# Where the per-chunk side work (layer outputs, xa copy, sums over d) sits among the product groups

A Trainium2 kernel in raw Bass, reviewed for correctness before it was run.

## The reference

~~~python
import numpy as np
import jax
import jax.numpy as jnp
def _softmax(x, axis=-1):
    return jax.nn.softmax(x, axis=axis)
def _gelu(x):
    return jax.nn.gelu(x, approximate=True)
def _silu(x):
    return jax.nn.silu(x)
def _sigmoid(x):
    return jax.nn.sigmoid(x)
def _layernorm(x, axis=-1, eps=1e-05):
    m = jnp.mean(x, axis=axis, keepdims=True)
    v = jnp.var(x, axis=axis, keepdims=True)
    return (x - m) / jnp.sqrt(v + eps)
def _scatter_add(tgt, idx, src, axis=0):
    return tgt.at[idx].add(src)
def _segment_sum(src, seg, n):
    return jax.ops.segment_sum(src, seg, n)
kernel_name = 'mk_dlrm_tower_d1_rec_r8_4e9ac8'
def setup_inputs(seed: int=0):
    np.random.seed(seed)
    _w = jnp.asarray
    def _rec_inputs():
        import jax
        import jax.numpy as jnp
        _tk = jax.random.key(seed)
        dense_ctx = jax.random.normal(jax.random.fold_in(_tk, 190), (2048, 16), jnp.float32)
        ids = jnp.stack([jax.random.randint(jax.random.fold_in(_tk, 200 + f), (2048,), 0, v, jnp.int32) for f, v in enumerate([1250, 1250, 12500, 1250, 125000, 1000, 1250, 1250, 125000, 1250, 1250, 1250, 1000, 1250, 1250, 12500, 1000, 12500, 1250, 12500, 1250, 1250, 12500, 1250, 12500, 125000, 12500, 125000, 125000, 1000, 12500, 1250, 1000, 1250, 125000, 12500, 1000, 1250, 1250])], axis=1)
        tbl_0 = 0.05 * jax.random.normal(jax.random.fold_in(_tk, 500 + 0), (1250, 16), jnp.float32)
        tbl_1 = 0.05 * jax.random.normal(jax.random.fold_in(_tk, 500 + 1), (1250, 16), jnp.float32)
        tbl_2 = 0.05 * jax.random.normal(jax.random.fold_in(_tk, 500 + 2), (12500, 16), jnp.float32)
        tbl_3 = 0.05 * jax.random.normal(jax.random.fold_in(_tk, 500 + 3), (1250, 16), jnp.float32)
        tbl_4 = 0.05 * jax.random.normal(jax.random.fold_in(_tk, 500 + 4), (125000, 16), jnp.float32)
        tbl_5 = 0.05 * jax.random.normal(jax.random.fold_in(_tk, 500 + 5), (1000, 16), jnp.float32)
        tbl_6 = 0.05 * jax.random.normal(jax.random.fold_in(_tk, 500 + 6), (1250, 16), jnp.float32)
        tbl_7 = 0.05 * jax.random.normal(jax.random.fold_in(_tk, 500 + 7), (1250, 16), jnp.float32)
        tbl_8 = 0.05 * jax.random.normal(jax.random.fold_in(_tk, 500 + 8), (125000, 16), jnp.float32)
        tbl_9 = 0.05 * jax.random.normal(jax.random.fold_in(_tk, 500 + 9), (1250, 16), jnp.float32)
        tbl_10 = 0.05 * jax.random.normal(jax.random.fold_in(_tk, 500 + 10), (1250, 16), jnp.float32)
        tbl_11 = 0.05 * jax.random.normal(jax.random.fold_in(_tk, 500 + 11), (1250, 16), jnp.float32)
        tbl_12 = 0.05 * jax.random.normal(jax.random.fold_in(_tk, 500 + 12), (1000, 16), jnp.float32)
        tbl_13 = 0.05 * jax.random.normal(jax.random.fold_in(_tk, 500 + 13), (1250, 16), jnp.float32)
        tbl_14 = 0.05 * jax.random.normal(jax.random.fold_in(_tk, 500 + 14), (1250, 16), jnp.float32)
        tbl_15 = 0.05 * jax.random.normal(jax.random.fold_in(_tk, 500 + 15), (12500, 16), jnp.float32)
        tbl_16 = 0.05 * jax.random.normal(jax.random.fold_in(_tk, 500 + 16), (1000, 16), jnp.float32)
        tbl_17 = 0.05 * jax.random.normal(jax.random.fold_in(_tk, 500 + 17), (12500, 16), jnp.float32)
        tbl_18 = 0.05 * jax.random.normal(jax.random.fold_in(_tk, 500 + 18), (1250, 16), jnp.float32)
        tbl_19 = 0.05 * jax.random.normal(jax.random.fold_in(_tk, 500 + 19), (12500, 16), jnp.float32)
        tbl_20 = 0.05 * jax.random.normal(jax.random.fold_in(_tk, 500 + 20), (1250, 16), jnp.float32)
        tbl_21 = 0.05 * jax.random.normal(jax.random.fold_in(_tk, 500 + 21), (1250, 16), jnp.float32)
        tbl_22 = 0.05 * jax.random.normal(jax.random.fold_in(_tk, 500 + 22), (12500, 16), jnp.float32)
        tbl_23 = 0.05 * jax.random.normal(jax.random.fold_in(_tk, 500 + 23), (1250, 16), jnp.float32)
        tbl_24 = 0.05 * jax.random.normal(jax.random.fold_in(_tk, 500 + 24), (12500, 16), jnp.float32)
        tbl_25 = 0.05 * jax.random.normal(jax.random.fold_in(_tk, 500 + 25), (125000, 16), jnp.float32)
        tbl_26 = 0.05 * jax.random.normal(jax.random.fold_in(_tk, 500 + 26), (12500, 16), jnp.float32)
        tbl_27 = 0.05 * jax.random.normal(jax.random.fold_in(_tk, 500 + 27), (125000, 16), jnp.float32)
        tbl_28 = 0.05 * jax.random.normal(jax.random.fold_in(_tk, 500 + 28), (125000, 16), jnp.float32)
        tbl_29 = 0.05 * jax.random.normal(jax.random.fold_in(_tk, 500 + 29), (1000, 16), jnp.float32)
        tbl_30 = 0.05 * jax.random.normal(jax.random.fold_in(_tk, 500 + 30), (12500, 16), jnp.float32)
        tbl_31 = 0.05 * jax.random.normal(jax.random.fold_in(_tk, 500 + 31), (1250, 16), jnp.float32)
        tbl_32 = 0.05 * jax.random.normal(jax.random.fold_in(_tk, 500 + 32), (1000, 16), jnp.float32)
        tbl_33 = 0.05 * jax.random.normal(jax.random.fold_in(_tk, 500 + 33), (1250, 16), jnp.float32)
        tbl_34 = 0.05 * jax.random.normal(jax.random.fold_in(_tk, 500 + 34), (125000, 16), jnp.float32)
        tbl_35 = 0.05 * jax.random.normal(jax.random.fold_in(_tk, 500 + 35), (12500, 16), jnp.float32)
        tbl_36 = 0.05 * jax.random.normal(jax.random.fold_in(_tk, 500 + 36), (1000, 16), jnp.float32)
        tbl_37 = 0.05 * jax.random.normal(jax.random.fold_in(_tk, 500 + 37), (1250, 16), jnp.float32)
        tbl_38 = 0.05 * jax.random.normal(jax.random.fold_in(_tk, 500 + 38), (1250, 16), jnp.float32)
        _rk = jax.random.fold_in(_tk, 7)
        W_top1 = 0.0606339 * jax.random.normal(jax.random.fold_in(_tk, 801), (272, 512), jnp.float32)
        W_top2 = 0.0441942 * jax.random.normal(jax.random.fold_in(_tk, 802), (512, 256), jnp.float32)
        W_top3 = 0.0625 * jax.random.normal(jax.random.fold_in(_tk, 803), (256, 1), jnp.float32)
        b_top1 = jnp.zeros((512,), jnp.float32)
        b_top2 = jnp.zeros((256,), jnp.float32)
        return (dense_ctx, ids, tbl_0, tbl_1, tbl_2, tbl_3, tbl_4, tbl_5, tbl_6, tbl_7, tbl_8, tbl_9, tbl_10, tbl_11, tbl_12, tbl_13, tbl_14, tbl_15, tbl_16, tbl_17, tbl_18, tbl_19, tbl_20, tbl_21, tbl_22, tbl_23, tbl_24, tbl_25, tbl_26, tbl_27, tbl_28, tbl_29, tbl_30, tbl_31, tbl_32, tbl_33, tbl_34, tbl_35, tbl_36, tbl_37, tbl_38, W_top1, b_top1, W_top2, b_top2, W_top3)
    dense_ctx, ids, tbl_0, tbl_1, tbl_2, tbl_3, tbl_4, tbl_5, tbl_6, tbl_7, tbl_8, tbl_9, tbl_10, tbl_11, tbl_12, tbl_13, tbl_14, tbl_15, tbl_16, tbl_17, tbl_18, tbl_19, tbl_20, tbl_21, tbl_22, tbl_23, tbl_24, tbl_25, tbl_26, tbl_27, tbl_28, tbl_29, tbl_30, tbl_31, tbl_32, tbl_33, tbl_34, tbl_35, tbl_36, tbl_37, tbl_38, W_top1, b_top1, W_top2, b_top2, W_top3 = _rec_inputs()
    def _L0_rec_setup():
        import jax, jax.numpy as jnp
        import numpy as np
        B, F0, D = (256, 39, 16)
        LAYER_SIZES = [128, 128, 128]
        key = jax.random.key(seed)
        ks = jax.random.split(key, 1 + 2 * len(LAYER_SIZES))
        inputs = jax.random.normal(ks[0], (B, F0, D), dtype=jnp.float32)
        out = {'inputs': inputs}
        field_nums = [F0]
        for i, size in enumerate(LAYER_SIZES):
            fk = field_nums[-1]
            fan_in = F0 * fk
            scale = np.sqrt(2.0 / (fan_in + size)).astype(np.float32)
            out[f'w{i}'] = jax.random.normal(ks[1 + 2 * i], (F0, fk, size), dtype=jnp.float32) * scale
            out[f'b{i}'] = jnp.zeros((size,), dtype=jnp.float32)
            field_nums.append(size // 2)
        return out
    _L0_rec_all = _L0_rec_setup()
    _L0_rec_in = {k: v for k, v in _L0_rec_all.items() if k in ('w0', 'w1', 'w2', 'b0', 'b1', 'b2')}
    del _L0_rec_all
    return {'dense_ctx': dense_ctx, 'ids': ids, 'tbl_0': tbl_0, 'tbl_1': tbl_1, 'tbl_2': tbl_2, 'tbl_3': tbl_3, 'tbl_4': tbl_4, 'tbl_5': tbl_5, 'tbl_6': tbl_6, 'tbl_7': tbl_7, 'tbl_8': tbl_8, 'tbl_9': tbl_9, 'tbl_10': tbl_10, 'tbl_11': tbl_11, 'tbl_12': tbl_12, 'tbl_13': tbl_13, 'tbl_14': tbl_14, 'tbl_15': tbl_15, 'tbl_16': tbl_16, 'tbl_17': tbl_17, 'tbl_18': tbl_18, 'tbl_19': tbl_19, 'tbl_20': tbl_20, 'tbl_21': tbl_21, 'tbl_22': tbl_22, 'tbl_23': tbl_23, 'tbl_24': tbl_24, 'tbl_25': tbl_25, 'tbl_26': tbl_26, 'tbl_27': tbl_27, 'tbl_28': tbl_28, 'tbl_29': tbl_29, 'tbl_30': tbl_30, 'tbl_31': tbl_31, 'tbl_32': tbl_32, 'tbl_33': tbl_33, 'tbl_34': tbl_34, 'tbl_35': tbl_35, 'tbl_36': tbl_36, 'tbl_37': tbl_37, 'tbl_38': tbl_38, 'W_top1': W_top1, 'b_top1': b_top1, 'W_top2': W_top2, 'b_top2': b_top2, 'W_top3': W_top3, 'L0_rec_w0': _L0_rec_in['w0'], 'L0_rec_w1': _L0_rec_in['w1'], 'L0_rec_w2': _L0_rec_in['w2'], 'L0_rec_b0': _L0_rec_in['b0'], 'L0_rec_b1': _L0_rec_in['b1'], 'L0_rec_b2': _L0_rec_in['b2']}
def reference(dense_ctx, ids, tbl_0, tbl_1, tbl_2, tbl_3, tbl_4, tbl_5, tbl_6, tbl_7, tbl_8, tbl_9, tbl_10, tbl_11, tbl_12, tbl_13, tbl_14, tbl_15, tbl_16, tbl_17, tbl_18, tbl_19, tbl_20, tbl_21, tbl_22, tbl_23, tbl_24, tbl_25, tbl_26, tbl_27, tbl_28, tbl_29, tbl_30, tbl_31, tbl_32, tbl_33, tbl_34, tbl_35, tbl_36, tbl_37, tbl_38, W_top1, b_top1, W_top2, b_top2, W_top3, L0_rec_w0, L0_rec_w1, L0_rec_w2, L0_rec_b0, L0_rec_b1, L0_rec_b2):
    import jax
    import jax.numpy as jnp
    def _L0_rec_ref(inputs, w0, w1, w2, b0, b1, b2):
        import jax, jax.numpy as jnp
        import numpy as np
        B, F0, D = (256, 39, 16)
        LAYER_SIZES = [128, 128, 128]
        x0 = inputs
        xk = inputs
        params = [(w0, b0), (w1, b1), (w2, b2)]
        n_layers = len(params)
        direct = []
        for idx, (W, b) in enumerate(params):
            z = jnp.einsum('bhd,bkd,hks->bsd', x0, xk, W) + b[None, :, None]
            z = jax.nn.relu(z)
            if idx != n_layers - 1:
                half = z.shape[1] // 2
                xk = z[:, :half, :]
                direct.append(z[:, half:, :])
            else:
                direct.append(z)
        logit = jnp.sum(jnp.concatenate(direct, axis=1), axis=-1)
        return logit
    e = jnp.stack([tbl_0[ids[:, 0]], tbl_1[ids[:, 1]], tbl_2[ids[:, 2]], tbl_3[ids[:, 3]], tbl_4[ids[:, 4]], tbl_5[ids[:, 5]], tbl_6[ids[:, 6]], tbl_7[ids[:, 7]], tbl_8[ids[:, 8]], tbl_9[ids[:, 9]], tbl_10[ids[:, 10]], tbl_11[ids[:, 11]], tbl_12[ids[:, 12]], tbl_13[ids[:, 13]], tbl_14[ids[:, 14]], tbl_15[ids[:, 15]], tbl_16[ids[:, 16]], tbl_17[ids[:, 17]], tbl_18[ids[:, 18]], tbl_19[ids[:, 19]], tbl_20[ids[:, 20]], tbl_21[ids[:, 21]], tbl_22[ids[:, 22]], tbl_23[ids[:, 23]], tbl_24[ids[:, 24]], tbl_25[ids[:, 25]], tbl_26[ids[:, 26]], tbl_27[ids[:, 27]], tbl_28[ids[:, 28]], tbl_29[ids[:, 29]], tbl_30[ids[:, 30]], tbl_31[ids[:, 31]], tbl_32[ids[:, 32]], tbl_33[ids[:, 33]], tbl_34[ids[:, 34]], tbl_35[ids[:, 35]], tbl_36[ids[:, 36]], tbl_37[ids[:, 37]], tbl_38[ids[:, 38]]], axis=1)
    z = _L0_rec_ref(e, L0_rec_w0, L0_rec_w1, L0_rec_w2, L0_rec_b0, L0_rec_b1, L0_rec_b2)
    z = z.reshape(z.shape[0], -1)
    h = jnp.concatenate([z, dense_ctx], axis=1)
    h = jnp.maximum(h @ W_top1 + b_top1, 0.0)
    h = jnp.maximum(h @ W_top2 + b_top2, 0.0)
    y = h @ W_top3
    return y
_drawn_inputs = setup_inputs
def setup_inputs(seed=0):
    import zlib
    import numpy as np
    out = dict(_drawn_inputs(seed))
    spreads = {'b_top1': (0.0, 2.0),
     'b_top2': (0.0, 2.0),
     'L0_rec_b0': (0.0, 0.339),
     'L0_rec_b1': (0.0, 0.527),
     'L0_rec_b2': (0.0, 0.8)}
    factors = {'tbl_0': 8.0,
     'tbl_1': 8.0,
     'tbl_2': 8.0,
     'tbl_3': 8.0,
     'tbl_4': 8.0,
     'tbl_5': 8.0,
     'tbl_6': 8.0,
     'tbl_7': 8.0,
     'tbl_8': 8.0,
     'tbl_9': 8.0,
     'tbl_10': 8.0,
     'tbl_11': 8.0,
     'tbl_12': 8.0,
     'tbl_13': 8.0,
     'tbl_14': 8.0,
     'tbl_15': 8.0,
     'tbl_16': 8.0,
     'tbl_17': 8.0,
     'tbl_18': 8.0,
     'tbl_19': 8.0,
     'tbl_20': 8.0,
     'tbl_21': 8.0,
     'tbl_22': 8.0,
     'tbl_23': 8.0,
     'tbl_24': 8.0,
     'tbl_25': 8.0,
     'tbl_26': 8.0,
     'tbl_27': 8.0,
     'tbl_28': 8.0,
     'tbl_29': 8.0,
     'tbl_30': 8.0,
     'tbl_31': 8.0,
     'tbl_32': 8.0,
     'tbl_33': 8.0,
     'tbl_34': 8.0,
     'tbl_35': 8.0,
     'tbl_36': 8.0,
     'tbl_37': 8.0,
     'tbl_38': 8.0,
     'L0_rec_w0': 8.0,
     'L0_rec_w1': 6.25,
     'L0_rec_w2': 4.662,
     'dense_ctx': 8.0}
    for name, (base, spread) in spreads.items():
        noise = np.random.default_rng([zlib.crc32(name.encode()), seed]).standard_normal(out[name].shape)
        drawn = base * np.exp(spread * noise) if base else spread * noise
        out[name] = jnp.asarray(drawn.astype(out[name].dtype))
    for name, factor in factors.items():
        out[name] = (out[name] * factor).astype(out[name].dtype)
    return out
~~~

## The kernel before

This version passed the check below.

~~~python
from contextlib import ExitStack
import concourse.bass as bass
import concourse.mybir as mybir
import numpy as np
B, F, D = 2048, 39, 16
S, H = 128, 64
N = B * D
CB = 32
CN = CB * D
CHUNKS = B // CB
GB = 128
GATHERS = B // GB
PER_GATHER = GB // CB
SHIFTS = (F + 1) // 2
JT = 3
T0 = -(-SHIFTS // JT)
LAST0 = (SHIFTS - JT * (T0 - 1)) * F
XROWS = F + SHIFTS - 1
TK = -(-F // 2)
PAIR = 2
WHOLE, BY_POOL, BY_DVE = "whole", "low parts by GpSimd", "low parts by VectorE"
KINDS = {
    0: [BY_POOL, BY_DVE, BY_POOL, WHOLE],
    1: [WHOLE, BY_POOL, BY_DVE, BY_POOL, WHOLE, BY_POOL, WHOLE, BY_DVE, BY_POOL, WHOLE],
}
KINDS[2] = KINDS[1]
WHOLE_SLOTS, POOL_SLOTS, SPLIT_SLOTS = 3, 2, 5
AFTER, OUT2, XA, OUT0 = 5, 3, 2, 3
T1, T2 = 512, 256
CTX = 16
MB = 512
STAGED = {0: 0, 1: T0, 2: T0 + TK}
TURNED = T0 + 2 * TK
ALL_TILES = TURNED + T0
class Group:
    def __init__(self, stage, chunk, g, counts):
        total = T0 if stage == 0 else TK
        self.stage, self.chunk, self.g, self.kind = stage, chunk, g, KINDS[stage][g]
        self.tiles = range(PAIR * g, min(PAIR * (g + 1), total))
        self.ends_layer = self.tiles[-1] == total - 1
        self.rows = 128 if stage else (LAST0 if self.ends_layer else JT * F)
        self.split = self.kind != WHOLE
        self.n = counts["all"]
        self.k = counts["split"]
        self.of_kind = counts[self.kind]
        counts["all"] += 1
        counts["split"] += self.split
        counts[self.kind] += 1
        self.slot = self.of_kind % {WHOLE: WHOLE_SLOTS, BY_POOL: POOL_SLOTS, BY_DVE: 1}[self.kind]
        self.split_slot = self.k % SPLIT_SLOTS
def plan():
    counts = dict.fromkeys(("all", "split", WHOLE, BY_POOL, BY_DVE), 0)
    order = [(0, 0)]
    for c in range(CHUNKS):
        order += [(1, c)] + [(0, c + 1)] * (c + 1 < CHUNKS) + [(2, c)]
    return {(stage, c): [Group(stage, c, g, counts) for g in range(len(KINDS[stage]))]
            for stage, c in order}
PLAN = plan()
EVERY = [g for gs in PLAN.values() for g in gs]
SPLITS = [g for g in EVERY if g.split]
WHOLES = [g for g in EVERY if not g.split]
LIKE = 2
PER = {"all": sum(map(len, KINDS.values())),
       "split": sum(k != WHOLE for ks in KINDS.values() for k in ks),
       BY_POOL: sum(k == BY_POOL for ks in KINDS.values() for k in ks),
       BY_DVE: sum(k == BY_DVE for ks in KINDS.values() for k in ks)}
assert (PER["all"] - PER["split"]) % WHOLE_SLOTS == 0
assert PER[BY_POOL] % POOL_SLOTS == 0 and PER["split"] % SPLIT_SLOTS == 0
WHOLE_TILE, SPLIT_TILE = {}, {}
for _stage in range(3):
    for _group in PLAN[_stage, 0]:
        for _t in _group.tiles:
            _to = SPLIT_TILE if _group.split else WHOLE_TILE
            _to[_stage, _t] = len(_to)
def tower(nc, tables, ids, ctx_t, staged, wt1, wt1c, wt2, cols, out):
    f32, f32r, i32 = mybir.dt.float32, mybir.dt.float32r, mybir.dt.int32
    ALU, ACT, AX = mybir.AluOpType, mybir.ActivationFunctionType, mybir.AxisListType
    x0_dram = nc.dram_tensor("x0_rows", (XROWS, N), f32, kind="Internal").ap()
    feats_dram = nc.dram_tensor("feats_all", (128, 2, B), f32, kind="Internal").ap()
    with ExitStack() as stack:
        def sb(name, shape, dt=f32):
            return stack.enter_context(nc.sbuf_tensor(name, shape, dt))
        def bank(name, banks=1):
            return stack.enter_context(nc.psum_tensor(name, [128, banks * 512], f32))
        def sem(name):
            return stack.enter_context(nc.semaphore(name))
        w_whole = sb("w_whole", [128, len(WHOLE_TILE), S])
        w_high = sb("w_high", [128, len(SPLIT_TILE), S], f32r)
        w_low = sb("w_low", [128, len(SPLIT_TILE), S], f32r)
        cols_sb = sb("cols_sb", [128, 3 + T1 // 128 + 2 * (T2 // 128)])
        bias = [cols_sb[:, i:i + 1] for i in range(3)]
        bt1 = [cols_sb[:, 3 + i:4 + i] for i in range(4)]
        bt2 = [cols_sb[:, 7 + i:8 + i] for i in range(2)]
        wt3 = [cols_sb[:, 9 + i:10 + i] for i in range(2)]
        ids_sb = [sb(f"ids{i}", [GB, F], i32) for i in range(2)]
        rows_sb = [sb(f"rows{i}", [GB, F * D]) for i in range(2)]
        xh = [sb(f"xh{i}", [128, TK, CN]) for i in range(2)]
        xa = sb("xa", [JT * F, CN])
        xb = sb("xb", [JT * F, T0, CN])
        prod_whole = sb("prod_whole", [128, WHOLE_SLOTS, PAIR, CN])
        prod_pool = sb("prod_pool", [128, POOL_SLOTS, PAIR, CN])
        high = sb("high", [128, SPLIT_SLOTS, PAIR, CN], f32r)
        low = sb("low", [128, SPLIT_SLOTS, PAIR, CN], f32r)
        direct = sb("direct", [128, CN])
        last = sb("last", [128, CN])
        chunk_feats = [sb(f"chunk_feats{i}", [128, 2, CB]) for i in range(2)]
        stage_sb = xh[1][:, :, :].rearrange("p t n -> p (t n)")[:, 0:ALL_TILES * S].rearrange(
            "p (t s) -> p t s", s=S)
        flat = xh[0][:, :, :].rearrange("p t n -> p (t n)")
        n1, n2 = T1 // 128, T2 // 128
        wt1_sb = flat[:, 0:2 * T1].rearrange("p (i n) -> p i n", n=T1)
        wt2_sb = flat[:, 1024:1024 + n1 * T2].rearrange("p (i n) -> p i n", n=T2)
        wt1c_sb = flat[0:CTX, 2048:2048 + T1]
        ctx_sb = flat[0:CTX, 2560:2560 + B]
        feats = flat[:, 4608:4608 + 2 * B].rearrange("p (i b) -> p i b", b=B)
        h1 = xh[1][:, 0:n1, :]
        h2 = xh[1][:, n1:n1 + n2, :]
        y_sb = xh[1][0:1, 8:8 + B // MB, :]
        z = [bank(f"z{i}") for i in range(3)]
        xk = [bank("x1"), bank("x2")]
        xa_ps = bank("xa_ps")
        prod_dve = bank("prod_dve", PAIR)
        prod_dve_v = prod_dve[:, :].rearrange("p (i n) -> p i n", n=CN)
        mlp = [prod_dve[:, 0:512], prod_dve[:, 512:1024], xa_ps[:, :]]
        staged_loaded = sem("staged_loaded")
        cols_loaded = sem("cols_loaded")
        mlp_loaded = sem("mlp_loaded")
        w0_summed = sem("w0_summed")
        w_rounded = sem("w_rounded")
        w_ready = sem("w_ready")
        pads_cleared = sem("pads_cleared")
        ids_loaded = [sem(f"ids_loaded{i}") for i in range(2)]
        gather_begun = sem("gather_begun")
        gathered = [sem(f"gathered{i}") for i in range(2)]
        stored = [sem(f"stored{i}") for i in range(2)]
        xh_loaded = [sem(f"xh_loaded{i}") for i in range(2)]
        x0_loaded = sem("x0_loaded")
        xa_copied = sem("xa_copied")
        products_ready = sem("products_ready")
        high_ready = sem("high_ready")
        low_by_pool = sem("low_by_pool")
        low_by_dve = sem("low_by_dve")
        products_used = sem("products_used")
        relu_done = [sem(f"relu{i}_done") for i in range(3)]
        direct_summed = sem("direct_summed")
        feats_stored = [sem(f"feats_stored{i}") for i in range(2)]
        feats_loaded = [sem(f"feats_loaded{i}") for i in range(B // MB)]
        last_summed = sem("last_summed")
        hidden1_done = sem("hidden1_done")
        hidden1_relu = sem("hidden1_relu")
        hidden2_done = sem("hidden2_done")
        hidden2_relu = sem("hidden2_relu")
        y_done = sem("y_done")
        y_copied = sem("y_copied")
        y_stored = sem("y_stored")
        def groups(stage, c):
            return PLAN[stage, c if isinstance(c, int) else LIKE + (stage == 0)]
        def count(c, group, value, per):
            if isinstance(c, int):
                return value
            return (c - group.chunk) * PER[per] + value
        def wait_count(engine, semaphore, c, group, value, per):
            if value > 0:
                engine.wait_ge(semaphore, count(c, group, value, per))
        def wait_made(engine, stage, c):
            group = groups(stage, c)[-1]
            wait_count(engine, products_ready, c, group, group.n + 1, "all")
        def over_chunks(engine, step):
            step(0, 0)
            step(1, 1)
            with engine.Fori(1, CHUNKS // 2 - 1) as i:
                step(2 * i, 0)
                step(2 * i + 1, 1)
            step(CHUNKS - 2, 0)
            step(CHUNKS - 1, 1)
        block = stack.enter_context(nc.Block())
        @block.sync
        def _(sp):
            def load_ids(t, p):
                sp.dma_start(ids_sb[p][:, :], ids[bass.ds(t * GB, GB), :]).then_inc(ids_loaded[p], 16)
            def store_rows(t, p, uses):
                sp.wait_ge(gathered[p], uses * F * 16)
                src = rows_sb[p][:, :].rearrange("b (f d) -> b f d", d=D)
                dst = x0_dram.rearrange("f (b d) -> b f d", d=D)[bass.ds(t * GB, GB), :, :]
                sp.dma_start(dst[:, 0:F, :], src).then_inc(stored[p], 16)
                sp.dma_start(dst[:, F:XROWS, :], src[:, 0:XROWS - F, :]).then_inc(stored[p], 16)
            def load_pairs(c):
                col = x0_dram[:, bass.ds(c * CN, CN)]
                for jj in range(JT):
                    n = (SHIFTS - jj + JT - 1) // JT
                    at = slice(jj * F, (jj + 1) * F)
                    sp.dma_start(xa[at, :], col[0:F, :]).then_inc(x0_loaded, 16)
                    step = col.ap[0][0]
                    shifted = bass.AP(tensor=col.tensor, offset=col.offset + jj * step,
                                      ap=[[step, F], [JT * step, n], [1, CN]])
                    sp.dma_start(xb[at, 0:n, :], shifted).then_inc(x0_loaded, 16)
            def load_fields(c, p):
                col = x0_dram[:, bass.ds(c * CN, CN)]
                step = col.ap[0][0]
                for hh in range(2):
                    n = (F + 1 - hh) // 2
                    spread = bass.AP(tensor=col.tensor, offset=col.offset + hh * step,
                                     ap=[[0, H], [2 * step, n], [1, CN]])
                    sp.dma_start(xh[p][hh * H:(hh + 1) * H, 0:n, :], spread).then_inc(xh_loaded[p], 16)
            def store_feats(c, p):
                sp.wait_ge(direct_summed, c + 1)
                sp.wait_ge(last_summed, c + 1)
                sp.dma_start(feats_dram[:, :, bass.ds(c * CB, CB)],
                             chunk_feats[p][:, :, :]).then_inc(feats_stored[p], 16)
            def block_of_chunks(t, p, uses, first=False, next_ids=True, next_rows=True):
                sp.wait_ge(stored[p], uses * 32)
                for q in range(PER_GATHER):
                    c = PER_GATHER * t + q
                    if not (first and q == 0):
                        wait_made(sp, 0, c - 1)
                    load_pairs(c)
                    if not (first and q < 2):
                        wait_made(sp, 2, c - 2)
                    elif q == 1:
                        sp.wait_ge(pads_cleared, 2)
                    load_fields(c, q % 2)
                    if not (first and q < 3):
                        store_feats(c - 3, (q + 1) % 2)
                    if q == 0 and next_ids:
                        sp.wait_ge(gathered[p], uses * F * 16)
                        load_ids(t + 2, p)
                if next_rows:
                    store_rows(t + 1, 1 - p, uses if p == 0 else uses + 1)
            load_ids(0, 0)
            load_ids(1, 1)
            sp.dma_start(stage_sb, staged).then_inc(staged_loaded, 16)
            sp.dma_start(cols_sb[:, :], cols).then_inc(cols_loaded, 16)
            store_rows(0, 0, 1)
            block_of_chunks(0, 0, 1, first=True)
            block_of_chunks(1, 1, 1)
            with sp.Fori(1, GATHERS // 2 - 1) as i:
                block_of_chunks(2 * i, 0, i + 1)
                block_of_chunks(2 * i + 1, 1, i + 1)
            block_of_chunks(GATHERS - 2, 0, GATHERS // 2, next_ids=False)
            block_of_chunks(GATHERS - 1, 1, GATHERS // 2, next_ids=False, next_rows=False)
            wait_made(sp, 2, CHUNKS - 2)
            for dst, src in ((wt1_sb, wt1), (wt2_sb, wt2), (wt1c_sb, wt1c), (ctx_sb, ctx_t)):
                sp.dma_start(dst, src).then_inc(mlp_loaded, 16)
            for c in range(CHUNKS - 3, CHUNKS):
                store_feats(c, c % 2)
            for p in range(2):
                sp.wait_ge(feats_stored[p], 16 * CHUNKS // 2)
            for m in range(B // MB):
                at = slice(m * MB, (m + 1) * MB)
                sp.dma_start(feats[:, :, at], feats_dram[:, :, at]).then_inc(feats_loaded[m], 16)
            sp.wait_ge(y_copied, B // MB)
            sp.dma_start(out.rearrange("(m b) o -> o m b", b=MB), y_sb).then_inc(y_stored, 16)
            sp.wait_ge(y_stored, 16)
        @block.gpsimd
        def _(pool):
            def begin_gather(p, uses, first=False):
                pool.wait_ge(ids_loaded[p], uses * 16)
                if not first:
                    pool.wait_ge(stored[p], (uses - 1) * 32)
                pool.sem_inc(gather_begun, 1)
            def gather(p, f):
                pool.indirect_dma_start(
                    rows_sb[p][:, f * D:(f + 1) * D], None, tables[f],
                    bass.IndirectOffsetOnAxis(ap=ids_sb[p][:, f:f + 1], axis=0),
                ).then_inc(gathered[p], 16)
            def chunk(c, p=None, fields=()):
                fields = list(fields)
                stages = [(1, c), (0, c + 1), (2, c)]
                if isinstance(c, int) and c == CHUNKS - 1:
                    stages.pop(1)
                mine = [(g, at) for s, at in stages for g in groups(s, at) if g.kind == BY_POOL]
                for i, (g, at) in enumerate(mine):
                    low_parts(g, at)
                    share = -(-len(fields) // (len(mine) - i))
                    for _ in range(share):
                        gather(p, fields.pop(0))
            def low_parts(g, c):
                wait_count(pool, high_ready, c, g, g.k + 1, "split")
                n = len(g.tiles)
                pool.tensor_tensor(
                    low[0:g.rows, g.split_slot, 0:n, :], prod_pool[0:g.rows, g.slot, 0:n, :],
                    high[0:g.rows, g.split_slot, 0:n, :].bitcast(f32), ALU.subtract,
                ).then_inc(low_by_pool, 1)
            pool.memset(xh[0][H:128, TK - 1, :], 0.0).then_inc(pads_cleared, 1)
            begin_gather(0, 1, True)
            for f in range(F):
                gather(0, f)
            pool.wait_ge(w_ready, 1)
            pool.memset(xh[1][H:128, TK - 1, :], 0.0).then_inc(pads_cleared, 1)
            pool.wait_ge(pads_cleared, 2)
            begin_gather(1, 1, True)
            for g in groups(0, 0):
                if g.kind == BY_POOL:
                    low_parts(g, 0)
            half = (F + 1) // 2
            chunk(0, 1, range(half))
            chunk(1, 1, range(half, F))
            quarters = [range(F * q // PER_GATHER, F * (q + 1) // PER_GATHER) for q in range(PER_GATHER)]
            with pool.Fori(0, GATHERS // 2 - 1) as i:
                for p in range(2):
                    begin_gather(p, i + 2)
                    for q in range(PER_GATHER):
                        chunk(i * (2 * PER_GATHER) + (2 + PER_GATHER * p + q), p, quarters[q])
            for c in range(2 + PER_GATHER * (GATHERS - 2), CHUNKS):
                chunk(c)
        @block.vector
        def _(dve):
            def low_parts(g, c):
                wait_count(dve, high_ready, c, g, g.k + 1, "split")
                n = len(g.tiles)
                dve.tensor_tensor(
                    low[0:g.rows, g.split_slot, 0:n, :], prod_dve_v[0:g.rows, 0:n, :],
                    high[0:g.rows, g.split_slot, 0:n, :].bitcast(f32), ALU.subtract,
                ).then_inc(low_by_dve, 1)
            def products(stage, c, spread, shared, after=None):
                owed = None
                for g in groups(stage, c):
                    if g.kind == WHOLE:
                        into = prod_whole[:, g.slot, :, :]
                        if g.of_kind >= WHOLE_SLOTS:
                            wait_count(dve, products_used, c, g,
                                       WHOLES[g.of_kind - WHOLE_SLOTS].n + 1, "all")
                    elif g.kind == BY_POOL:
                        into = prod_pool[:, g.slot, :, :]
                        wait_count(dve, low_by_pool, c, g, g.of_kind - POOL_SLOTS + 1, BY_POOL)
                    else:
                        into = prod_dve_v
                        wait_count(dve, low_by_dve, c, g, g.of_kind, BY_DVE)
                    n = len(g.tiles)
                    t = slice(g.tiles[0], g.tiles[0] + n)
                    dve.tensor_tensor(
                        into[0:g.rows, 0:n, :], spread[0:g.rows, t, :],
                        shared[0:g.rows, :].unsqueeze(1).broadcast_to([g.rows, n, CN]), ALU.mult,
                    ).then_inc(products_ready, 1)
                    if owed:
                        low_parts(owed, c)
                    owed = g if g.kind == BY_DVE else None
                    if g.g == AFTER and after:
                        after()
                assert not owed
            def sum_over_d(into, src, done):
                dve.tensor_reduce(into, src[:, :].rearrange("p (b d) -> p b d", d=D),
                                  axis=AX.X, op=ALU.add).then_inc(done, 1)
            def sum_last(c, p):
                dve.wait_ge(relu_done[2], c + 1)
                sum_over_d(chunk_feats[p][:, 1, :], last, last_summed)
            def sum_direct(c, p):
                dve.wait_ge(relu_done[1], 3 * c + 3)
                if not isinstance(c, int) or c >= 2:
                    dve.wait_ge(feats_stored[p], 8 * (c - p))
                sum_over_d(chunk_feats[p][:, 0, :], direct, direct_summed)
            def layer0(c):
                dve.wait_ge(x0_loaded, (c + 1) * 2 * JT * 16)
                dve.wait_ge(xa_copied, c + 1)
                products(0, c, xb, xa_ps)
            def chunk(c, p):
                dve.wait_ge(xh_loaded[p], 16 * (c - p) + 32)
                dve.wait_ge(relu_done[0], 3 * c + 2)
                begun = isinstance(c, int) and c == 0
                products(1, c, xh[p], xk[0], None if begun else lambda: sum_last(c - 1, 1 - p))
                if not (isinstance(c, int) and c == CHUNKS - 1):
                    layer0(c + 1)
                dve.wait_ge(relu_done[1], 3 * c + 2)
                products(2, c, xh[p], xk[1], lambda: sum_direct(c, p))
            dve.wait_ge(staged_loaded, 16)
            dve.tensor_tensor(stage_sb[:, 0:T0, :], stage_sb[:, 0:T0, :],
                              stage_sb[:, TURNED:TURNED + T0, :], ALU.add).then_inc(w0_summed, 1)
            dve.wait_ge(w0_summed, 1)
            firsts = [g for stage in range(3) for g in PLAN[stage, 0]]
            def weight_tiles(g):
                n = len(g.tiles)
                to = (SPLIT_TILE if g.split else WHOLE_TILE)[g.stage, g.tiles[0]]
                at = STAGED[g.stage] + g.tiles[0]
                return slice(to, to + n), stage_sb[:, at:at + n, :]
            for g in firsts:
                to, src = weight_tiles(g)
                dve.tensor_copy((w_high if g.split else w_whole)[:, to, :], src).then_inc(w_rounded, 1)
            dve.wait_ge(w_rounded, len(firsts))
            for g in firsts:
                if g.split:
                    to, src = weight_tiles(g)
                    last_low = dve.tensor_tensor(w_low[:, to, :], src, w_high[:, to, :].bitcast(f32),
                                                 ALU.subtract)
            last_low.then_inc(w_ready, 1)
            dve.wait_ge(pads_cleared, 1)
            layer0(0)
            over_chunks(dve, chunk)
            sum_last(CHUNKS - 1, 1)
            for m in range(B // MB):
                dve.wait_ge(y_done, m + 1)
                dve.tensor_copy(y_sb[:, m, :], mlp[2][0:1, :]).then_inc(y_copied, 1)
        @block.tensor
        def _(pe):
            def contract(stage, c):
                if not (isinstance(c, int) and c == 0):
                    pe.wait_ge(relu_done[stage], (1 if stage == 2 else 3) * c)
                for g in groups(stage, c):
                    def mm(weights, table, src, i, is_last=False):
                        t = g.tiles[i]
                        return pe.matmul(
                            z[stage][:, :], weights[0:g.rows, table[stage, t], :],
                            src[0:g.rows, i, :], start=t == 0 and weights is not w_low and src is not lows,
                            stop=g.ends_layer and is_last)
                    every = range(len(g.tiles))
                    lows = None
                    if g.kind == WHOLE:
                        wait_count(pe, products_ready, c, g, g.n + 1, "all")
                        src = prod_whole[:, g.slot, :, :]
                        for i in every:
                            done = mm(w_whole, WHOLE_TILE, src, i, i == every[-1])
                    else:
                        wait_count(pe, high_ready, c, g, g.k + 1, "split")
                        highs = high[:, g.split_slot, :, :]
                        lows = low[:, g.split_slot, :, :]
                        for i in every:
                            mm(w_high, SPLIT_TILE, highs, i)
                            mm(w_low, SPLIT_TILE, highs, i)
                        made = low_by_pool if g.kind == BY_POOL else low_by_dve
                        wait_count(pe, made, c, g, g.of_kind + 1, g.kind)
                        for i in every:
                            done = mm(w_high, SPLIT_TILE, lows, i, i == every[-1])
                    done.then_inc(products_used, 1)
            def chunk(c, p):
                contract(1, c)
                if not (isinstance(c, int) and c == CHUNKS - 1):
                    contract(0, c + 1)
                contract(2, c)
            pe.wait_ge(w_ready, 1)
            contract(0, 0)
            over_chunks(pe, chunk)
            pe.wait_ge(mlp_loaded, 64)
            pe.wait_ge(cols_loaded, 16)
            for m in range(B // MB):
                at = slice(m * MB, (m + 1) * MB)
                pe.wait_ge(feats_loaded[m], 16)
                for j in range(n1):
                    k = n1 * m + j
                    if k >= 2:
                        pe.wait_ge(hidden1_relu, k - 1)
                    if m and j < 2:
                        pe.wait_ge(hidden2_relu, n2 * m - 1 + j)
                    js = slice(j * 128, (j + 1) * 128)
                    acc = mlp[k % 2]
                    pe.matmul(acc, wt1_sb[:, 0, js], feats[:, 0, at], start=True, stop=False)
                    pe.matmul(acc, wt1_sb[:, 1, js], feats[:, 1, at], start=False, stop=False)
                    pe.matmul(acc, wt1c_sb[:, js], ctx_sb[:, at], start=False,
                              stop=True).then_inc(hidden1_done, 1)
                pe.wait_ge(hidden1_relu, n1 * (m + 1))
                for j in range(n2):
                    js = slice(j * 128, (j + 1) * 128)
                    for i in range(n1):
                        mm = pe.matmul(mlp[j], wt2_sb[:, i, js], h1[:, i, :],
                                       start=i == 0, stop=i == n1 - 1)
                    mm.then_inc(hidden2_done, 1)
                pe.wait_ge(hidden2_relu, n2 * (m + 1))
                if m:
                    pe.wait_ge(y_copied, m)
                for i in range(n2):
                    mm = pe.matmul(mlp[2][0:1, :], wt3[i], h2[:, i, :], start=i == 0, stop=i == n2 - 1)
                mm.then_inc(y_done, 1)
        @block.scalar
        def _(act):
            def layer_out(stage, c):
                end = groups(stage, c)[-1]
                wait_count(act, products_used, c, end, end.n + 1, "all")
                begun = isinstance(c, int) and c == 0
                if stage == 2:
                    if not begun:
                        act.wait_ge(last_summed, c)
                    act.activation(last[:, :], z[2][:, :], ACT.Relu,
                                   bias=bias[2]).then_inc(relu_done[2], 1)
                    return
                if not begun:
                    wait_made(act, stage + 1, c - 1)
                feed = slice(0, H) if stage == 0 else slice(H, 128)
                leave = slice(H, 128) if stage == 0 else slice(0, H)
                for half in (slice(0, H), slice(H, 128)):
                    act.activation(xk[stage][half, :], z[stage][feed, :], ACT.Relu,
                                   bias=bias[stage][feed, :]).then_inc(relu_done[stage], 1)
                if stage == 0 and not begun:
                    act.wait_ge(direct_summed, c)
                act.activation(direct[leave, :], z[stage][leave, :], ACT.Relu,
                               bias=bias[stage][leave, :]).then_inc(relu_done[stage], 1)
            def copy_xa(c):
                act.wait_ge(x0_loaded, (c + 1) * 2 * JT * 16)
                if not (isinstance(c, int) and c == 0):
                    wait_made(act, 0, c - 1)
                act.activation(xa_ps[0:JT * F, :], xa[:, :], ACT.Copy).then_inc(xa_copied, 1)
            def round_group(g, c):
                wait_count(act, products_ready, c, g, g.n + 1, "all")
                if g.k >= SPLIT_SLOTS:
                    wait_count(act, products_used, c, g, SPLITS[g.k - SPLIT_SLOTS].n + 1, "all")
                n = len(g.tiles)
                src = prod_pool[:, g.slot, :, :] if g.kind == BY_POOL else prod_dve_v
                act.activation(high[0:g.rows, g.split_slot, 0:n, :], src[0:g.rows, 0:n, :],
                               ACT.Copy).then_inc(high_ready, 1)
            def round_stage(stage, c, between=()):
                between = dict(between)
                for i, g in enumerate(g for g in groups(stage, c) if g.split):
                    round_group(g, c)
                    if i in between:
                        between[i]()
            def chunk(c, p):
                final = isinstance(c, int) and c == CHUNKS - 1
                begun = isinstance(c, int) and c == 0
                during1 = {}
                if not begun:
                    during1[OUT2] = lambda: layer_out(2, c - 1)
                if not final:
                    during1[XA] = lambda: copy_xa(c + 1)
                round_stage(1, c, during1)
                if not final:
                    round_stage(0, c + 1)
                layer_out(1, c)
                round_stage(2, c, {} if final else {OUT0: lambda: layer_out(0, c + 1)})
            act.wait_ge(cols_loaded, 16)
            copy_xa(0)
            round_stage(0, 0)
            layer_out(0, 0)
            over_chunks(act, chunk)
            layer_out(2, CHUNKS - 1)
            for m in range(B // MB):
                for j in range(n1):
                    k = n1 * m + j
                    act.wait_ge(hidden1_done, k + 1)
                    if m and j == 0:
                        act.wait_ge(hidden2_done, n2 * m)
                    act.activation(h1[:, j, :], mlp[k % 2], ACT.Relu,
                                   bias=bt1[j]).then_inc(hidden1_relu, 1)
                for j in range(n2):
                    act.wait_ge(hidden2_done, n2 * m + j + 1)
                    if m and j == 0:
                        act.wait_ge(y_done, m)
                    act.activation(h2[:, j, :], mlp[j], ACT.Relu,
                                   bias=bt2[j]).then_inc(hidden2_relu, 1)
def kernel(**inputs):
    import concourse.bacc as bacc
    from concourse.bass_utils import run_bass_kernel_spmd
    a = {k: np.ascontiguousarray(np.asarray(v)) for k, v in inputs.items()}
    w0 = a["L0_rec_w0"]
    w0a = np.zeros((128, T0, S), w0.dtype)
    w0b = np.zeros((128, T0, S), w0.dtype)
    first = np.arange(F)
    for j in range(SHIFTS):
        second = (first + j) % F
        at = slice(j % JT * F, (j % JT + 1) * F)
        w0a[at, j // JT] = w0[first, second]
        if j:
            w0b[at, j // JT] = w0[second, first]
    def by_fields(w):
        tiles = np.zeros((2 * TK, H, w.shape[2]), w.dtype)
        tiles[:F] = w
        return np.ascontiguousarray(tiles.reshape(TK, 2 * H, w.shape[2]).transpose(1, 0, 2))
    def by_128(m):
        return np.ascontiguousarray(m.reshape(-1, 128, m.shape[1]).transpose(1, 0, 2))
    turned = np.r_[H:S, 0:H]
    wt1 = a["W_top1"]
    cols = np.concatenate(
        [a["L0_rec_b0"].reshape(1, S), a["L0_rec_b1"][turned].reshape(1, S),
         a["L0_rec_b2"].reshape(1, S), a["b_top1"].reshape(-1, 128), a["b_top2"].reshape(-1, 128),
         a["W_top3"].reshape(-1, 128)]).T
    arrays = {
        "ids": a["ids"],
        "ctx_t": np.ascontiguousarray(a["dense_ctx"].T),
        "staged": np.concatenate([w0a, by_fields(a["L0_rec_w1"][:, :, turned]),
                                  by_fields(a["L0_rec_w2"]), w0b], axis=1),
        "wt1": by_128(np.concatenate([wt1[H:2 * H], wt1[0:H], wt1[2 * H:4 * H]])),
        "wt1c": np.ascontiguousarray(wt1[4 * H:]),
        "wt2": by_128(a["W_top2"]),
        "cols": np.ascontiguousarray(cols),
    }
    names = list(arrays)
    for f in range(F):
        arrays[f"tbl_{f}"] = a[f"tbl_{f}"]
    nc = bacc.Bacc("TRN2", target_bir_lowering=False, num_devices=1)
    dram = {k: nc.dram_tensor(k, v.shape, mybir.dt.from_np(v.dtype), kind="ExternalInput").ap()
            for k, v in arrays.items()}
    out = nc.dram_tensor("out", (B, 1), mybir.dt.float32, kind="ExternalOutput").ap()
    tower(nc, [dram[f"tbl_{f}"] for f in range(F)], *[dram[k] for k in names], out)
    r = run_bass_kernel_spmd(nc, [arrays], core_ids=[0])
    return r.results[0]["out"]
~~~

## The change

The change retunes the software pipeline of the three-layer tower. On ScalarE, the layer 2 output of the previous chunk and the copy of the next chunk's `xa` each move one rounded group later. On VectorE, the two sums over d move one product group later. Each engine thereby gets further into its main stream of products and roundings before it turns to side work; the arithmetic, buffers and semaphores stay as they were.

~~~diff
--- before.py
+++ after.py
@@ -24,9 +24,9 @@
     1: [WHOLE, BY_POOL, BY_DVE, BY_POOL, WHOLE, BY_POOL, WHOLE, BY_DVE, BY_POOL, WHOLE],
 }
 KINDS[2] = KINDS[1]
 WHOLE_SLOTS, POOL_SLOTS, SPLIT_SLOTS = 3, 2, 5
-AFTER, OUT2, XA, OUT0 = 5, 3, 2, 3
+AFTER, OUT2, XA, OUT0 = 6, 4, 3, 3
 T1, T2 = 512, 256
 CTX = 16
 MB = 512
 STAGED = {0: 0, 1: T0, 2: T0 + TK}
~~~

## The check

The check is the build for the chip, then a run in the instruction-level simulator with its race detector on. The run must end, and the outputs must be finite and agree with the reference within bounds. The ways it can end:

A. it passes
B. a data race: two accesses to the same memory (SBUF, PSUM or DRAM) that nothing orders, a PSUM bank conflict among them
C. a semaphore race: a wait that different increments can meet, or an increment or clear that is not ordered with a wait and can change what the wait sees
D. deadlock or hang: instructions wait on each other for ever, whether the build finds the cycle, the simulator stops, or the run times out
E. NaN or inf turns up in an output or on the way
F. wrong values: finite, but they differ from the reference by more than the check allows
G. a read of memory that was never written or still holds another tile's data, or an access out of bounds
H. the build refuses the kernel: no space, an operand or instruction that the hardware rules do not allow, or a check of the builder such as low-precision accumulation
I. the chip stops the program with an error

## The review, before the run

The diff moves instructions only within engine streams. No shape, dtype, slot count or weight layout changes, so the main risk is cross-engine order.

**What the constants select.** Stages 1 and 2 have ten groups:
- g0 WHOLE, g1 POOL, g2 DVE, g3 POOL, g4 WHOLE
- g5 POOL, g6 WHOLE, g7 DVE, g8 POOL, g9 WHOLE

`AFTER` is compared with `g.g`, which counts every group. `OUT2`, `XA` and `OUT0` are compared with `i` in `enumerate(g for g in groups(stage, c) if g.split)`, which counts only split groups. The split indices map as 0→g1, 1→g2, 2→g3, 3→g5, 4→g7, 5→g8.

- Old: `AFTER`=5 is g5, and `OUT2`=3 is also g5.
- New: `AFTER`=6 is g6, and `OUT2`=4 is g7.

**Layer 2 output against `sum_last` (least trusted).** In stage 1 of chunk c, VectorE issues the product of g6 and then calls `sum_last(c - 1, 1 - p)`. That starts with `dve.wait_ge(relu_done[2], c + 1)`, which for argument c-1 means `relu_done[2]` ≥ c. The product of g7 comes later in the same stream.

`relu_done[2]` is raised only in `layer_out(2, ...)`. ScalarE calls that for c-1 after `round_group` of split index 4, which is g7. `round_group` begins with `wait_count(act, products_ready, c, g, g.n + 1, "all")`, so it needs the g7 product.

With numbers, at the first chunk that has `after`, c = 1:
- Group numbers: (0,0) is 0–3, (1,0) is 4–13, (0,1) is 14–17, (2,0) is 18–27, (1,1) is 28–37. So g6 is n=34 and g7 is n=35.
- VectorE has raised `products_ready` to 35 and waits for `relu_done[2]` ≥ 1. The value is 0.
- ScalarE has rounded g1, g2, g3 and g5 and run `copy_xa(2)`. It waits for `products_ready` ≥ 36 before it can reach `layer_out(2, 0)`.

Each waits for an instruction behind the other's wait. Nothing else increments `relu_done[2]`; the other call, `layer_out(2, CHUNKS - 1)`, is after the loop. In the old order ScalarE needed only g5, which VectorE had issued before its wait.

The rest then stalls: TensorE waits for `high_ready` ≥ 23 with 22 reached, GpSimd waits for the high part of g8, and sync stops at `wait_made(sp, 0, c - 1)` for chunk 3. No timing can avoid the cycle.

**Checked and safe:**
- Chunk 0 passes. `begun` gives `None` for `after` in stage 1 and leaves out `during1[OUT2]`.
- `during1` keys 4 and 3 are distinct and both are below six splits, so no side work is dropped.
- `sum_direct(c)` after g6 of stage 2 waits for `relu_done[1]` ≥ 3c+3. All three increments come from `layer_out(1, c)`, which precedes `round_stage(2, ...)`.
- `layer_out(0, c+1)` after g5 of stage 2 waits for `direct_summed` ≥ c+1. VectorE needs only g6 first; g6's WHOLE slot was last held by group 3 of stage 0, whose use by TensorE does not depend on this ScalarE step.
- `copy_xa(c+1)` after g5 is behind `wait_made(act, 0, c - 1)` for its argument, and VectorE waits for `xa_copied`. The single bank `xa_ps` has ordered access, as the Trainium skill's "PSUM — Partial Sum Buffer" requires of two engines on one bank.
- `direct`, `last` and `xk` keep their guards: `direct_summed`, `last_summed` and `wait_made(act, stage + 1, c - 1)`.
- At g6 `owed` is `None`, because g5 is BY_POOL. The low parts of g7 still follow the g8 product.
- Feature stores: `feats_stored` for c-2 depends on sums of earlier chunks only.
- Numerics, padding and uninitialised reads are untouched.

Chances: A 2%, B 1%, C 0.5%, D 95%, E 0.3%, F 0.5%, G 0.3%, H 0.2%, I 0.2%.

Forecast: D

## The result

The version deadlocked.

~~~text
DeadlockException: Deadlock detected!
simulate(): machine quiescent with 43 timeline(s) still parked — deadlock:
  core 0 I-1826: parked on SemWait { wait: SyncWait { sync_type: semaphore, id: 125, ant_name: Some("relu2_done"), wait_mode: sem_ge_imm, wait_value: Some(1), wait_reg: None }, receive_overhead_ns: 7 }
  core 0 I-1828: parked on DeviceAcquire { device: Engine { engine: DVE, component: WAIT_STAGE }, role: OTHER, parts: DeviceParts { mask: 65535, mode: 0 } }
  core 0 I-1830: parked on DeviceAcquire { device: Engine { engine: DVE, component: WAIT_STAGE }, role: OTHER, parts: DeviceParts { mask: 65535, mode: 0 } }
  core 0 I-1832: parked on DeviceAcquire { device: Engine { engine: DVE, component: WAIT_STAGE }, role: OTHER, parts: DeviceParts { mask: 65535, mode: 0 } }
  core 0 I-1834: parked on DeviceAcquire { device: Engine { engine: DVE, component: WAIT_STAGE }, role: OTHER, parts: DeviceParts { mask: 65535, mode: 0 } }
  core 0 I-1837: parked on DeviceAcquire { device: Engine { engine: DVE, component: WAIT_STAGE }, role: OTHER, parts: DeviceParts { mask: 65535, mode: 0 } }
  core 0 I-2544: parked on DeviceAcquire { device: Engine { engine: PE, component: WAIT_STAGE }, role: OTHER, parts: DeviceParts { mask: 65535, mode: 0 } }
  core 0 I-2544: parked on SemWait { wait: SyncWait { sync_type: semaphore, id: 119, ant_name: Some("high_ready"), wait_mode: sem_ge_imm, wait_value: Some(23), wait_reg: None }, receive_overhead_ns: 29 }
  core 0 I-2545: parked on DeviceAcquire { device: Engine { engine: PE, component: WAIT_STAGE }, role: OTHER, parts: DeviceParts { mask: 65535, mode: 0 } }
  core 0 I-2546: parked on DeviceAcquire { device: Engine { engine: PE, component: WAIT_STAGE }, role: OTHER, parts: DeviceParts { mask: 65535, mode: 0 } }
  core 0 I-2547: parked on DeviceAcquire { device: Engine { engine: PE, component: WAIT_STAGE }, role: OTHER, parts: DeviceParts { mask: 65535, mode: 0 } }
  core 0 I-2549: parked on DeviceAcquire { device: Engine { engine: PE, component: WAIT_STAGE }, role: OTHER, parts: DeviceParts { mask: 65535, mode: 0 } }
  core 0 I-2550: parked on DeviceAcquire { device: Engine { engine: PE, component: WAIT_STAGE }, role: OTHER, parts: DeviceParts { mask: 65535, mode: 0 } }
  core 0 I-2552: parked on DeviceAcquire { device: Engine { engine: PE, component: WAIT_STAGE }, role: OTHER, parts: DeviceParts { mask: 65535, mode: 0 } }
  core 0 I-2553: parked on DeviceAcquire { device: Engine { engine: PE, component: WAIT_STAGE }, role: OTHER, parts: DeviceParts { mask: 65535, mode: 0 } }
[cut]
~~~

## The repair

A later version passed the same check. Against the failing version:

~~~diff
--- before.py
+++ after.py
@@ -25,7 +25,7 @@
 }
 KINDS[2] = KINDS[1]
 WHOLE_SLOTS, POOL_SLOTS, SPLIT_SLOTS = 3, 2, 5
-AFTER, OUT2, XA, OUT0 = 6, 4, 3, 3
+AFTER, OUT2, XA, OUT0 = 9, 5, 2, 5
 T1, T2 = 512, 256
 CTX = 16
 MB = 512
@@ -335,7 +335,7 @@
                     if owed:
                         low_parts(owed, c)
                     owed = g if g.kind == BY_DVE else None
-                    if g.g == AFTER and after:
+                    if g.g == AFTER + 0 and after:
                         after()
                 assert not owed
             def sum_over_d(into, src, done):
~~~

## Which parts matter

Each of these was run through the same check:

- only the part of the repair at lines 28 to 28 (from `AFTER, OUT2, XA, OUT0 = 6, 4, 3, 3`) of the failing version: passed the check
- only the part of the repair at lines 338 to 338 (from `if g.g == AFTER and after:`) of the failing version: deadlocked, as before

## Why

**The fault** is the pair `AFTER` and `OUT2` in `AFTER, OUT2, XA, OUT0 = 6, 4, 3, 3`. The two numbers count different things. `AFTER` is compared with `g.g`, over all ten groups of stage 1 or 2. `OUT2` is compared with `i` in `enumerate(g for g in groups(stage, c) if g.split)`, over the six split groups g1, g2, g3, g5, g7, g8. So 6 means g6, while 4 means g7.

**Code order on VectorE, stage 1 of chunk 1:**
- It issues the product of g6.
- It calls `sum_last(c - 1, 1 - p)`, that is `sum_last(0, 0)`, whose `dve.wait_ge(relu_done[2], c + 1)` asks for 1.
- The product of g7 stands after this wait.

**Code order on ScalarE in the same chunk:**
- It rounds g1, g2, g3 and g5.
- It then runs `copy_xa(2)` and rounds g7.
- `layer_out(2, c - 1)`, which raises `relu_done[2]`, stands after the rounding of g7.

**Who waits for whom.** Layers run (0,0), (1,0), (0,1), (2,0), (1,1) and hold 4, 10, 4, 10 and 10 groups. In (1,1), g6 is therefore n=34 and g7 is n=35. VectorE stops with `products_ready` at 35. To round g7, ScalarE needs `products_ready` ≥ 36. VectorE thus waits for an increment behind ScalarE's wait, and ScalarE for a product behind VectorE's wait. Chunk 0 escapes because in stage 1 it passes `None` as `after` and omits `during1[OUT2]`.

**The message.** The first parked entry shows `relu2_done` at `wait_value: Some(1)`, which is `sum_last(0, 0)`. The instructions parked on VectorE's `WAIT_STAGE` are queued behind it. TensorE is parked on `high_ready` at 23. The layers before (1,1) hold 3+6+3+6 = 18 split groups, so g7 has k=22, and TensorE waits for exactly the rounding of g7. ScalarE's own entry lies in the cut part of the output, so its wait is read from the code.

**The repair.** Line 28 alone passed the check. Line 338 alone deadlocked; `AFTER + 0` equals `AFTER` and changes nothing.

Line 28 is a cure, because it breaks the cycle itself. `AFTER` = 9 puts `sum_last` behind the g9 product, and `OUT2` = 5 puts the layer 2 output behind the rounding of g8. All products that ScalarE needs first are then issued before VectorE waits.

**The other two values.** The passing run of line 28 changed all four together, so what follows is from the code and not run.
- `OUT0` belongs with `AFTER` = 9. In stage 2, VectorE then reaches `sum_direct` only after `low_parts` of g7, which needs g7 rounded. With `OUT0` left at 3, ScalarE would wait on `direct_summed` after g5, before rounding g7, which is a second cycle. `OUT0` = 5 avoids it.
- `XA` moving from 3 to 2 is not needed to break the cycle.

**A one-number change by the code (not run):** `AFTER` = 7 with the rest as in the failing version, since g7's product then precedes the wait. Setting only `OUT2` back to 3 would not do, because `during1[XA]` with `XA` = 3 would overwrite the same key and drop `layer_out(2, c - 1)`.

**Not settled:** whether any of these orders runs faster.

## On a chip

Yes, the fault would hang the chip: each engine's wait stands ahead, in its own in-order stream, of what the other engine needs, whatever the timing. This rests on the code's order and on the Trainium skill's "Debugging Trainium Hangs", which names an unsatisfiable set of semaphore waits as a cause of kernel hangs; no chip run is shown.

## The review in hindsight

The review forecast D and named the cycle. The deciding step was translating both constants into the same unit: "`AFTER`=6 is g6, and `OUT2`=4 is g7." It then placed each wait in its own stream and put numbers to the first chunk that has `after` in stage 1: `products_ready` at 35 against a need of 36, and `relu_done[2]` at 0 against a need of 1.

The tool output bears out two of its figures directly: `relu2_done` waited at 1, and `high_ready` waited at 23 on TensorE. Its stops for ScalarE, GpSimd and sync are not visible in the printed part of the output.

Its check of `OUT0` = 3 against `AFTER` = 6 agrees with the code for the version under review. It does not carry over to `AFTER` = 9, where the low parts of g7 come into that wait, and the review did not claim that it does. No real flaw shows.

## What to carry to other kernels

When a change moves side work within engine streams, convert every position constant to one common index before comparing; here one counted all groups and the other only the split ones. Then, for each moved wait, list what the signalling engine must finish before it signals, and check that the waiting engine has issued its share before the wait. Do this at the first trip on which the wait is live, since chunk 0 skipped both sides here. A semaphore that has its matching increment can still deadlock if that increment lies behind a wait for later work.
